# Redistribution of the hi/lo product tiles over the engines, with deeper z and split rings and the transposed-embedding staging buffer placed inside `last`

A Trainium2 kernel in raw Bass, reviewed for correctness before it was run.

## The reference

~~~python
import numpy as np
import jax
import jax.numpy as jnp
def _softmax(x, axis=-1):
    return jax.nn.softmax(x, axis=axis)
def _gelu(x):
    return jax.nn.gelu(x, approximate=True)
def _silu(x):
    return jax.nn.silu(x)
def _sigmoid(x):
    return jax.nn.sigmoid(x)
def _layernorm(x, axis=-1, eps=1e-05):
    m = jnp.mean(x, axis=axis, keepdims=True)
    v = jnp.var(x, axis=axis, keepdims=True)
    return (x - m) / jnp.sqrt(v + eps)
def _scatter_add(tgt, idx, src, axis=0):
    return tgt.at[idx].add(src)
def _segment_sum(src, seg, n):
    return jax.ops.segment_sum(src, seg, n)
kernel_name = 'mk_dlrm_tower_d1_rec_r8_4abdee'
def setup_inputs(seed: int=0):
    np.random.seed(seed)
    _w = jnp.asarray
    def _rec_inputs():
        import jax
        import jax.numpy as jnp
        _tk = jax.random.key(seed)
        dense_ctx = jax.random.normal(jax.random.fold_in(_tk, 190), (1024, 16), jnp.float32)
        ids = jnp.stack([jax.random.randint(jax.random.fold_in(_tk, 200 + f), (1024,), 0, v, jnp.int32) for f, v in enumerate([125000, 1000, 1250, 12500, 1000, 12500, 125000, 1000, 125000, 125000, 12500, 12500, 1000, 125000, 1250, 1250, 12500, 125000, 125000, 1250, 1000, 12500, 125000, 1250, 12500, 125000, 12500, 1000, 1000, 125000, 1250, 12500, 125000, 1250, 1250, 12500, 1250, 1250, 125000])], axis=1)
        tbl_0 = 0.05 * jax.random.normal(jax.random.fold_in(_tk, 500 + 0), (125000, 16), jnp.float32)
        tbl_1 = 0.05 * jax.random.normal(jax.random.fold_in(_tk, 500 + 1), (1000, 16), jnp.float32)
        tbl_2 = 0.05 * jax.random.normal(jax.random.fold_in(_tk, 500 + 2), (1250, 16), jnp.float32)
        tbl_3 = 0.05 * jax.random.normal(jax.random.fold_in(_tk, 500 + 3), (12500, 16), jnp.float32)
        tbl_4 = 0.05 * jax.random.normal(jax.random.fold_in(_tk, 500 + 4), (1000, 16), jnp.float32)
        tbl_5 = 0.05 * jax.random.normal(jax.random.fold_in(_tk, 500 + 5), (12500, 16), jnp.float32)
        tbl_6 = 0.05 * jax.random.normal(jax.random.fold_in(_tk, 500 + 6), (125000, 16), jnp.float32)
        tbl_7 = 0.05 * jax.random.normal(jax.random.fold_in(_tk, 500 + 7), (1000, 16), jnp.float32)
        tbl_8 = 0.05 * jax.random.normal(jax.random.fold_in(_tk, 500 + 8), (125000, 16), jnp.float32)
        tbl_9 = 0.05 * jax.random.normal(jax.random.fold_in(_tk, 500 + 9), (125000, 16), jnp.float32)
        tbl_10 = 0.05 * jax.random.normal(jax.random.fold_in(_tk, 500 + 10), (12500, 16), jnp.float32)
        tbl_11 = 0.05 * jax.random.normal(jax.random.fold_in(_tk, 500 + 11), (12500, 16), jnp.float32)
        tbl_12 = 0.05 * jax.random.normal(jax.random.fold_in(_tk, 500 + 12), (1000, 16), jnp.float32)
        tbl_13 = 0.05 * jax.random.normal(jax.random.fold_in(_tk, 500 + 13), (125000, 16), jnp.float32)
        tbl_14 = 0.05 * jax.random.normal(jax.random.fold_in(_tk, 500 + 14), (1250, 16), jnp.float32)
        tbl_15 = 0.05 * jax.random.normal(jax.random.fold_in(_tk, 500 + 15), (1250, 16), jnp.float32)
        tbl_16 = 0.05 * jax.random.normal(jax.random.fold_in(_tk, 500 + 16), (12500, 16), jnp.float32)
        tbl_17 = 0.05 * jax.random.normal(jax.random.fold_in(_tk, 500 + 17), (125000, 16), jnp.float32)
        tbl_18 = 0.05 * jax.random.normal(jax.random.fold_in(_tk, 500 + 18), (125000, 16), jnp.float32)
        tbl_19 = 0.05 * jax.random.normal(jax.random.fold_in(_tk, 500 + 19), (1250, 16), jnp.float32)
        tbl_20 = 0.05 * jax.random.normal(jax.random.fold_in(_tk, 500 + 20), (1000, 16), jnp.float32)
        tbl_21 = 0.05 * jax.random.normal(jax.random.fold_in(_tk, 500 + 21), (12500, 16), jnp.float32)
        tbl_22 = 0.05 * jax.random.normal(jax.random.fold_in(_tk, 500 + 22), (125000, 16), jnp.float32)
        tbl_23 = 0.05 * jax.random.normal(jax.random.fold_in(_tk, 500 + 23), (1250, 16), jnp.float32)
        tbl_24 = 0.05 * jax.random.normal(jax.random.fold_in(_tk, 500 + 24), (12500, 16), jnp.float32)
        tbl_25 = 0.05 * jax.random.normal(jax.random.fold_in(_tk, 500 + 25), (125000, 16), jnp.float32)
        tbl_26 = 0.05 * jax.random.normal(jax.random.fold_in(_tk, 500 + 26), (12500, 16), jnp.float32)
        tbl_27 = 0.05 * jax.random.normal(jax.random.fold_in(_tk, 500 + 27), (1000, 16), jnp.float32)
        tbl_28 = 0.05 * jax.random.normal(jax.random.fold_in(_tk, 500 + 28), (1000, 16), jnp.float32)
        tbl_29 = 0.05 * jax.random.normal(jax.random.fold_in(_tk, 500 + 29), (125000, 16), jnp.float32)
        tbl_30 = 0.05 * jax.random.normal(jax.random.fold_in(_tk, 500 + 30), (1250, 16), jnp.float32)
        tbl_31 = 0.05 * jax.random.normal(jax.random.fold_in(_tk, 500 + 31), (12500, 16), jnp.float32)
        tbl_32 = 0.05 * jax.random.normal(jax.random.fold_in(_tk, 500 + 32), (125000, 16), jnp.float32)
        tbl_33 = 0.05 * jax.random.normal(jax.random.fold_in(_tk, 500 + 33), (1250, 16), jnp.float32)
        tbl_34 = 0.05 * jax.random.normal(jax.random.fold_in(_tk, 500 + 34), (1250, 16), jnp.float32)
        tbl_35 = 0.05 * jax.random.normal(jax.random.fold_in(_tk, 500 + 35), (12500, 16), jnp.float32)
        tbl_36 = 0.05 * jax.random.normal(jax.random.fold_in(_tk, 500 + 36), (1250, 16), jnp.float32)
        tbl_37 = 0.05 * jax.random.normal(jax.random.fold_in(_tk, 500 + 37), (1250, 16), jnp.float32)
        tbl_38 = 0.05 * jax.random.normal(jax.random.fold_in(_tk, 500 + 38), (125000, 16), jnp.float32)
        _rk = jax.random.fold_in(_tk, 7)
        W_top1 = 0.0606339 * jax.random.normal(jax.random.fold_in(_tk, 801), (272, 512), jnp.float32)
        W_top2 = 0.0441942 * jax.random.normal(jax.random.fold_in(_tk, 802), (512, 256), jnp.float32)
        W_top3 = 0.0625 * jax.random.normal(jax.random.fold_in(_tk, 803), (256, 1), jnp.float32)
        b_top1 = jnp.zeros((512,), jnp.float32)
        b_top2 = jnp.zeros((256,), jnp.float32)
        return (dense_ctx, ids, tbl_0, tbl_1, tbl_2, tbl_3, tbl_4, tbl_5, tbl_6, tbl_7, tbl_8, tbl_9, tbl_10, tbl_11, tbl_12, tbl_13, tbl_14, tbl_15, tbl_16, tbl_17, tbl_18, tbl_19, tbl_20, tbl_21, tbl_22, tbl_23, tbl_24, tbl_25, tbl_26, tbl_27, tbl_28, tbl_29, tbl_30, tbl_31, tbl_32, tbl_33, tbl_34, tbl_35, tbl_36, tbl_37, tbl_38, W_top1, b_top1, W_top2, b_top2, W_top3)
    dense_ctx, ids, tbl_0, tbl_1, tbl_2, tbl_3, tbl_4, tbl_5, tbl_6, tbl_7, tbl_8, tbl_9, tbl_10, tbl_11, tbl_12, tbl_13, tbl_14, tbl_15, tbl_16, tbl_17, tbl_18, tbl_19, tbl_20, tbl_21, tbl_22, tbl_23, tbl_24, tbl_25, tbl_26, tbl_27, tbl_28, tbl_29, tbl_30, tbl_31, tbl_32, tbl_33, tbl_34, tbl_35, tbl_36, tbl_37, tbl_38, W_top1, b_top1, W_top2, b_top2, W_top3 = _rec_inputs()
    def _L0_rec_setup():
        import jax, jax.numpy as jnp
        import numpy as np
        B, F, D = (1024, 39, 16)
        HIDDEN = [128, 128, 128]
        def _cin(x, Ws, bs):
            F0 = x.shape[1]
            h = x
            outs = []
            n = len(Ws)
            for i, (W, b) in enumerate(zip(Ws, bs)):
                L = W.shape[-1]
                Fk = h.shape[1]
                Wr = W.reshape(F0, Fk, L)
                z = jnp.einsum('bfd,bgd->bfgd', x, h)
                cur = jax.nn.relu(jnp.einsum('bfgd,fgl->bld', z, Wr) + b[None, :, None])
                if i != n - 1:
                    h = cur[:, :L // 2]
                    direct = cur[:, L // 2:]
                else:
                    direct = cur
                outs.append(direct)
            return jnp.concatenate(outs, axis=1).sum(-1)
        key = jax.random.key(seed)
        ks = jax.random.split(key, 8)
        x = jax.random.normal(ks[0], (B, F, D), dtype=jnp.float32)
        field_nums = [F]
        Ws, bs = ([], [])
        for i, L in enumerate(HIDDEN):
            fan_in = field_nums[0] * field_nums[-1]
            lim = np.sqrt(6.0 / fan_in)
            Ws.append(jax.random.uniform(ks[1 + i], (fan_in, L), jnp.float32, -lim, lim))
            bs.append(jnp.zeros((L,), jnp.float32))
            field_nums.append(L // 2)
        return {'x': x, 'W0': Ws[0], 'W1': Ws[1], 'W2': Ws[2], 'b0': bs[0], 'b1': bs[1], 'b2': bs[2]}
    _L0_rec_all = _L0_rec_setup()
    _L0_rec_in = {k: v for k, v in _L0_rec_all.items() if k in ('W0', 'W1', 'W2', 'b0', 'b1', 'b2')}
    del _L0_rec_all
    return {'dense_ctx': dense_ctx, 'ids': ids, 'tbl_0': tbl_0, 'tbl_1': tbl_1, 'tbl_2': tbl_2, 'tbl_3': tbl_3, 'tbl_4': tbl_4, 'tbl_5': tbl_5, 'tbl_6': tbl_6, 'tbl_7': tbl_7, 'tbl_8': tbl_8, 'tbl_9': tbl_9, 'tbl_10': tbl_10, 'tbl_11': tbl_11, 'tbl_12': tbl_12, 'tbl_13': tbl_13, 'tbl_14': tbl_14, 'tbl_15': tbl_15, 'tbl_16': tbl_16, 'tbl_17': tbl_17, 'tbl_18': tbl_18, 'tbl_19': tbl_19, 'tbl_20': tbl_20, 'tbl_21': tbl_21, 'tbl_22': tbl_22, 'tbl_23': tbl_23, 'tbl_24': tbl_24, 'tbl_25': tbl_25, 'tbl_26': tbl_26, 'tbl_27': tbl_27, 'tbl_28': tbl_28, 'tbl_29': tbl_29, 'tbl_30': tbl_30, 'tbl_31': tbl_31, 'tbl_32': tbl_32, 'tbl_33': tbl_33, 'tbl_34': tbl_34, 'tbl_35': tbl_35, 'tbl_36': tbl_36, 'tbl_37': tbl_37, 'tbl_38': tbl_38, 'W_top1': W_top1, 'b_top1': b_top1, 'W_top2': W_top2, 'b_top2': b_top2, 'W_top3': W_top3, 'L0_rec_W0': _L0_rec_in['W0'], 'L0_rec_W1': _L0_rec_in['W1'], 'L0_rec_W2': _L0_rec_in['W2'], 'L0_rec_b0': _L0_rec_in['b0'], 'L0_rec_b1': _L0_rec_in['b1'], 'L0_rec_b2': _L0_rec_in['b2']}
def reference(dense_ctx, ids, tbl_0, tbl_1, tbl_2, tbl_3, tbl_4, tbl_5, tbl_6, tbl_7, tbl_8, tbl_9, tbl_10, tbl_11, tbl_12, tbl_13, tbl_14, tbl_15, tbl_16, tbl_17, tbl_18, tbl_19, tbl_20, tbl_21, tbl_22, tbl_23, tbl_24, tbl_25, tbl_26, tbl_27, tbl_28, tbl_29, tbl_30, tbl_31, tbl_32, tbl_33, tbl_34, tbl_35, tbl_36, tbl_37, tbl_38, W_top1, b_top1, W_top2, b_top2, W_top3, L0_rec_W0, L0_rec_W1, L0_rec_W2, L0_rec_b0, L0_rec_b1, L0_rec_b2):
    import jax
    import jax.numpy as jnp
    def _L0_rec_ref(x, W0, W1, W2, b0, b1, b2):
        import jax, jax.numpy as jnp
        import numpy as np
        B, F, D = (1024, 39, 16)
        HIDDEN = [128, 128, 128]
        def _cin(x, Ws, bs):
            F0 = x.shape[1]
            h = x
            outs = []
            n = len(Ws)
            for i, (W, b) in enumerate(zip(Ws, bs)):
                L = W.shape[-1]
                Fk = h.shape[1]
                Wr = W.reshape(F0, Fk, L)
                z = jnp.einsum('bfd,bgd->bfgd', x, h)
                cur = jax.nn.relu(jnp.einsum('bfgd,fgl->bld', z, Wr) + b[None, :, None])
                if i != n - 1:
                    h = cur[:, :L // 2]
                    direct = cur[:, L // 2:]
                else:
                    direct = cur
                outs.append(direct)
            return jnp.concatenate(outs, axis=1).sum(-1)
        return _cin(x, [W0, W1, W2], [b0, b1, b2])
    e = jnp.stack([tbl_0[ids[:, 0]], tbl_1[ids[:, 1]], tbl_2[ids[:, 2]], tbl_3[ids[:, 3]], tbl_4[ids[:, 4]], tbl_5[ids[:, 5]], tbl_6[ids[:, 6]], tbl_7[ids[:, 7]], tbl_8[ids[:, 8]], tbl_9[ids[:, 9]], tbl_10[ids[:, 10]], tbl_11[ids[:, 11]], tbl_12[ids[:, 12]], tbl_13[ids[:, 13]], tbl_14[ids[:, 14]], tbl_15[ids[:, 15]], tbl_16[ids[:, 16]], tbl_17[ids[:, 17]], tbl_18[ids[:, 18]], tbl_19[ids[:, 19]], tbl_20[ids[:, 20]], tbl_21[ids[:, 21]], tbl_22[ids[:, 22]], tbl_23[ids[:, 23]], tbl_24[ids[:, 24]], tbl_25[ids[:, 25]], tbl_26[ids[:, 26]], tbl_27[ids[:, 27]], tbl_28[ids[:, 28]], tbl_29[ids[:, 29]], tbl_30[ids[:, 30]], tbl_31[ids[:, 31]], tbl_32[ids[:, 32]], tbl_33[ids[:, 33]], tbl_34[ids[:, 34]], tbl_35[ids[:, 35]], tbl_36[ids[:, 36]], tbl_37[ids[:, 37]], tbl_38[ids[:, 38]]], axis=1)
    z = _L0_rec_ref(e, L0_rec_W0, L0_rec_W1, L0_rec_W2, L0_rec_b0, L0_rec_b1, L0_rec_b2)
    z = z.reshape(z.shape[0], -1)
    h = jnp.concatenate([z, dense_ctx], axis=1)
    h = jnp.maximum(h @ W_top1 + b_top1, 0.0)
    h = jnp.maximum(h @ W_top2 + b_top2, 0.0)
    y = h @ W_top3
    return y
_drawn_inputs = setup_inputs
def setup_inputs(seed=0):
    import zlib
    import numpy as np
    out = dict(_drawn_inputs(seed))
    spreads = {'b_top1': (0.0, 2.0),
     'b_top2': (0.0, 2.0),
     'L0_rec_b0': (0.0, 0.333),
     'L0_rec_b1': (0.0, 0.48),
     'L0_rec_b2': (0.0, 0.8)}
    factors = {'tbl_0': 8.0,
     'tbl_1': 8.0,
     'tbl_2': 8.0,
     'tbl_3': 8.0,
     'tbl_4': 8.0,
     'tbl_5': 8.0,
     'tbl_6': 8.0,
     'tbl_7': 8.0,
     'tbl_8': 8.0,
     'tbl_9': 8.0,
     'tbl_10': 8.0,
     'tbl_11': 8.0,
     'tbl_12': 8.0,
     'tbl_13': 8.0,
     'tbl_14': 8.0,
     'tbl_15': 8.0,
     'tbl_16': 8.0,
     'tbl_17': 8.0,
     'tbl_18': 8.0,
     'tbl_19': 8.0,
     'tbl_20': 8.0,
     'tbl_21': 8.0,
     'tbl_22': 8.0,
     'tbl_23': 8.0,
     'tbl_24': 8.0,
     'tbl_25': 8.0,
     'tbl_26': 8.0,
     'tbl_27': 8.0,
     'tbl_28': 8.0,
     'tbl_29': 8.0,
     'tbl_30': 8.0,
     'tbl_31': 8.0,
     'tbl_32': 8.0,
     'tbl_33': 8.0,
     'tbl_34': 8.0,
     'tbl_35': 8.0,
     'tbl_36': 8.0,
     'tbl_37': 8.0,
     'tbl_38': 8.0,
     'L0_rec_W0': 8.0,
     'L0_rec_W1': 5.651,
     'L0_rec_W2': 4.837,
     'dense_ctx': 8.0}
    for name, (base, spread) in spreads.items():
        noise = np.random.default_rng([zlib.crc32(name.encode()), seed]).standard_normal(out[name].shape)
        drawn = base * np.exp(spread * noise) if base else spread * noise
        out[name] = jnp.asarray(drawn.astype(out[name].dtype))
    for name, factor in factors.items():
        out[name] = (out[name] * factor).astype(out[name].dtype)
    return out
~~~

## The kernel before

This version passed the check below.

~~~python
from contextlib import ExitStack
import concourse.bass as bass
from concourse import mybir
F32 = mybir.dt.float32
I32 = mybir.dt.int32
U32 = mybir.dt.uint32
ALU = mybir.AluOpType
ACT = mybir.ActivationFunctionType
AX = mybir.AxisListType
P = 128
B, F, D, L = 1024, 39, 16, 128
H = L // 2
NB = B // P
HD = D // 2
N = HD * P
BK = 512
NBK = N // BK
NST = 2 * NB
K = 3
SH = (F + 1) // 2
T0 = -(-SH // K)
R0 = K * F
XR = F + T0 * K - 1
T1 = -(-F // 2)
DN = 16
M1, M2 = 512, 256
F32R = mybir.dt.float32r
KINDS0 = "FDFFDFF"
KINDS1 = "".join("G" if t % 2 == 0 else "D" if t % 6 == 3 else "F" for t in range(T1))
KINDS = {0: KINDS0, 1: KINDS1, 2: KINDS1}
ROUND = T0 + 2 * T1
PAIR = 2 * ROUND
HEAD = T0 + T1
ROUND_KINDS = KINDS[0] + KINDS[2] + KINDS[1]
HEAD_KINDS = KINDS[0] + KINDS[1]
PAIR_KINDS = ROUND_KINDS + ROUND_KINDS
LAST_KINDS = ROUND_KINDS + KINDS[2]
RING = 4
SPLIT_RING = 3
XS_RING = 3
LAG_SUB = 2
LAG_READ = 3
def kind(kinds, i):
    return kinds[i] if i >= 0 else HEAD_KINDS[i + HEAD]
def splits(kinds, i, which="DG"):
    if i >= 0:
        return sum(k in which for k in kinds[:i + 1])
    return -sum(k in which for k in HEAD_KINDS[i + 1 + HEAD:])
def total(which, j):
    return sum(k in which for k in HEAD_KINDS) + j * sum(k in which for k in PAIR_KINDS)
def slot(i):
    return i % RING if i >= 0 else (PAIR + i) % RING
def split_slot(kinds, i):
    n = splits(kinds, i) - 1
    return n % SPLIT_RING if n >= 0 else (splits(PAIR_KINDS, PAIR - 1) + n) % SPLIT_RING
def before(i):
    m = i - 1
    while slot(m) != slot(i):
        m -= 1
    return m
def split_before(kinds, i):
    m = i - 1
    while m >= -HEAD and (kind(kinds, m) == "F" or split_slot(kinds, m) != split_slot(kinds, i)):
        m -= 1
    return m if m >= -HEAD else None
def start(j):
    return HEAD + PAIR * j
def rows1(t):
    return P if 2 * t + 1 < F else H
def which_tile(kinds, i):
    if i < 0:
        i += HEAD
        return (0, i) if i < T0 else (1, i - T0)
    if kinds is LAST_KINDS and i >= ROUND:
        return 2, i - ROUND
    i %= ROUND
    return (0, i) if i < T0 else (2, i - T0) if i < T0 + T1 else (1, i - T0 - T1)
def cin_tower(nc, dense, ids, tables, w_top1, b_top1, w_top2, b_top2, w_top3, w0, w1, w2, b0, b1, b2, out):
    xT = nc.dram_tensor("xT", [NB, 2, XR, N], F32, kind="Internal").ap()
    w0_cols = nc.dram_tensor("w0_cols", [F, XR, L], F32, kind="Internal").ap()
    w0_rows = nc.dram_tensor("w0_rows", [XR, F, L], F32, kind="Internal").ap()
    with ExitStack() as ctx:
        def sb(name, shape, dt=F32):
            return ctx.enter_context(nc.sbuf_tensor(name, shape, dt))
        def sem(name):
            return ctx.enter_context(nc.semaphore(name))
        curA, curB, h1, h2 = [ctx.enter_context(nc.psum_tensor(n, [P, N], F32)) for n in ("curA", "curB", "h1", "h2")]
        ident = sb("ident", [P, P])
        idx = sb("idx", [P, F], I32)
        emb = sb("emb", [P, F * D])
        dn = sb("dn", [P, NB, DN])
        xc = sb("xc", [F, N])
        xk = sb("xk", [R0, N])
        xs = sb("xs", [R0, XS_RING, N])
        xr = sb("xr", [P, T1, N])
        z = sb("z", [P, RING, N])
        zh = sb("zh", [P, SPLIT_RING, N], F32R)
        zl = sb("zl", [P, SPLIT_RING, N], F32R)
        direct = sb("direct", [P, N])
        last = sb("last", [P, N])
        zA = sb("zA", [P, B])
        zB = sb("zB", [P, B])
        sumA = sb("sumA", [P, P])
        sumB = sb("sumB", [P, P])
        bias0 = sb("bias0", [P, 1])
        bias1 = sb("bias1", [P, 1])
        bias2 = sb("bias2", [P, 1])
        bt1 = sb("bt1", [P, M1 // P])
        bt2 = sb("bt2", [P, M2 // P])
        wt3 = sb("wt3", [P, M2 // P])
        wf = {n: sb(f"wf{n}", [P, KINDS[n].count("F"), L]) for n in KINDS}
        wh = {n: sb(f"wh{n}", [P, len(KINDS[n]) - KINDS[n].count("F"), L], F32R) for n in KINDS}
        wl = {n: sb(f"wl{n}", [P, len(KINDS[n]) - KINDS[n].count("F"), L], F32R) for n in KINDS}
        def full_at(n, t):
            return KINDS[n][:t].count("F")
        def split_at(n, t):
            return t - full_at(n, t)
        per = N // L
        stage = {0: xr[:, 0:1, :].rearrange("p a (t l) -> p (a t) l", l=L)[:, 0:T0, :],
                 1: xr[:, 2:2 + -(-T1 // per), :].rearrange("p a (t l) -> p (a t) l", l=L)[:, 0:T1, :],
                 2: xr[:, 5:5 + -(-T1 // per), :].rearrange("p a (t l) -> p (a t) l", l=L)[:, 0:T1, :]}
        w0t = xr[:, 1:2, :].rearrange("p a (t l) -> p (a t) l", l=L)[:, 0:T0, :]
        emb1 = zB[:, 0:F * D]
        hid1 = xr[:, 0:M1 // P, :]
        hid2 = xr[:, 4:4 + M2 // P, :]
        y = xr[0:1, 6, :]
        wA = xr[:, 7, 0:M1]
        wB = xr[:, 7, M1:2 * M1]
        wC = xr[0:DN, 8, 0:M1]
        wt2 = xr[:, 9, :].rearrange("p (k n) -> p k n", n=M2)
        zC = xr[0:DN, 10, :]
        TOP_SLOTS = 11
        ident_zeroed = sem("ident_zeroed")
        ident_ready = sem("ident_ready")
        idx_loaded = sem("idx_loaded")
        gathered = sem("gathered")
        emb_copied = sem("emb_copied")
        small_loaded = sem("small_loaded")
        weights_loaded = sem("weights_loaded")
        w0_copied = sem("w0_copied")
        w0_zeroed = sem("w0_zeroed")
        w0_loaded = sem("w0_loaded")
        w0_summed = sem("w0_summed")
        w_hi = sem("w_hi")
        w_lo = sem("w_lo")
        transposed = sem("transposed")
        xc_copied = sem("xc_copied")
        xT_written = [sem(f"xT_written{h}") for h in range(2)]
        xk_loaded = sem("xk_loaded")
        xs_loaded = [sem(f"xs_loaded{r}") for r in range(XS_RING)]
        xr_loaded = [sem(f"xr_loaded{q}") for q in range(T1 // 2)]
        z_ready = sem("z_ready")
        hi_ready = sem("hi_ready")
        lo_dve = sem("lo_dve")
        lo_pool = sem("lo_pool")
        z_used = sem("z_used")
        read0 = sem("read0")
        read1 = sem("read1")
        read2 = sem("read2")
        sum_done = sem("sum_done")
        add_done = sem("add_done")
        top_loaded = sem("top_loaded")
        dense_turned = sem("dense_turned")
        dense_copied = sem("dense_copied")
        top_done = sem("top_done")
        top_read = sem("top_read")
        out_written = sem("out_written")
        block = ctx.enter_context(nc.Block())
        @block.gpsimd
        def _(pool):
            def load_ids(b):
                pool.dma_start(idx[:, :], ids[bass.ds(b * P, P), :]).then_inc(idx_loaded, 16)
            def gather(f, to):
                nc.gpsimd.indirect_dma_start(
                    out=to[:, f * D:(f + 1) * D], out_offset=None, in_=tables[f],
                    in_offset=bass.IndirectOffsetOnAxis(ap=idx[:, f:f + 1].bitcast(U32), axis=0),
                ).then_inc(gathered, 16)
            def subtract(kinds, j, i):
                if kind(kinds, i) == "G":
                    r = rows1(which_tile(kinds, i)[1])
                    q = split_slot(kinds, i)
                    pool.wait_ge(hi_ready, total("DG", j) + splits(kinds, i))
                    nc.gpsimd.tensor_tensor(zl[0:r, q, :], z[0:r, slot(i), :], zh[0:r, q, :],
                                            ALU.subtract).then_inc(lo_pool, 1)
            load_ids(0)
            nc.gpsimd.memset(ident[:], 1.0).then_inc(ident_zeroed, 1)
            pool.wait_ge(idx_loaded, 16)
            for f in range(F):
                gather(f, emb)
            pool.wait_ge(ident_zeroed, 1)
            nc.gpsimd.affine_select(out=ident[:], in_=ident[:], compare_op=ALU.is_equal, fill=0.0, base=0,
                                    pattern=[[-1, P]], channel_multiplier=1).then_inc(ident_ready, 1)
            pool.wait_ge(gathered, 16 * F)
            load_ids(1)
            pool.wait_ge(idx_loaded, 32)
            f = 0
            while f < F - T1:
                gather(f, emb1)
                f += 1
            for i in range(-HEAD, 0):
                if i >= -T1:
                    gather(f, emb1)
                    f += 1
                subtract(PAIR_KINDS, 0, i)
            def turn(kinds, j, gathers):
                f = 0
                first, step = 22, (PAIR - 26) / F
                for i in range(len(kinds)):
                    subtract(kinds, j, i)
                    if gathers and i == first:
                        pool.wait_ge(gathered, 16 * F * (j + 2))
                        pool.wait_ge(transposed, 4 * (j + 2))
                        load_ids(j + 2)
                    if gathers and i == first + 1:
                        pool.wait_ge(idx_loaded, 16 * (j + 3))
                        pool.nop(nofuse=True)
                    while gathers and f < F and i >= first + 1 + f * step:
                        gather(f, emb)
                        f += 1
                assert not gathers or f == F
            with pool.Fori(0, NB - 2) as j:
                turn(PAIR_KINDS, j, True)
            turn(PAIR_KINDS, NB - 2, False)
            turn(LAST_KINDS, NB - 1, False)
        @block.sync
        def _(sp):
            w0v = w0.rearrange("(f g) l -> f g l", f=F)
            sp.dma_start(w0_cols[:, 0:F, :], w0v).then_inc(w0_copied, 16)
            sp.dma_start(w0_cols[:, F:XR, :], w0v[:, 0:XR - F, :]).then_inc(w0_copied, 16)
            sp.dma_start(w0_rows[0:F, :, :], w0v).then_inc(w0_copied, 16)
            sp.dma_start(w0_rows[F:XR, :, :], w0v[0:XR - F, :, :]).then_inc(w0_copied, 16)
            full = P * (T1 - 1)
            for w, n, cols in ((w1, 1, ((0, H, H), (H, 0, H))), (w2, 2, ((0, 0, L),))):
                for to, fr, m in cols:
                    sp.dma_start(stage[n][:, 0:T1 - 1, to:to + m],
                                 w[0:full, fr:fr + m].rearrange("(t p) l -> p t l", p=P)).then_inc(weights_loaded, 16)
                    sp.dma_start(stage[n][0:H, T1 - 1, to:to + m],
                                 w[full:full + H, fr:fr + m]).then_inc(weights_loaded, 16)
            with nc.allow_non_contiguous_dma(reason="a few small columns"):
                sp.dma_start(bias0[:, :], b0.rearrange("(l o) -> l o", o=1)).then_inc(small_loaded, 16)
                b1v = b1.rearrange("(l o) -> l o", o=1)
                sp.dma_start(bias1[0:H, :], b1v[H:L, :]).then_inc(small_loaded, 16)
                sp.dma_start(bias1[H:L, :], b1v[0:H, :]).then_inc(small_loaded, 16)
                sp.dma_start(bias2[:, :], b2.rearrange("(l o) -> l o", o=1)).then_inc(small_loaded, 16)
                sp.dma_start(bt1[:, :], b_top1.rearrange("(m p) -> p m", p=P)).then_inc(small_loaded, 16)
                sp.dma_start(bt2[:, :], b_top2.rearrange("(m p) -> p m", p=P)).then_inc(small_loaded, 16)
                sp.dma_start(wt3[:, :], w_top3.rearrange("(m p) o -> p (m o)", p=P)).then_inc(small_loaded, 16)
                sp.dma_start(dn[:, :, :], dense.rearrange("(j p) c -> p j c", p=P)).then_inc(small_loaded, 16)
            sp.wait_ge(w0_copied, 64)
            sp.wait_ge(w0_zeroed, 1)
            for t in range(T0):
                for k in range(K):
                    s = K * t + k
                    if s < SH:
                        cols = bass.AP(w0_cols.tensor, s * L, [[(XR + 1) * L, F], [1, L]])
                        sp.dma_start(stage[0][k:R0:K, t, :], cols).then_inc(w0_loaded, 16)
                    if 0 < s < SH:
                        rows = bass.AP(w0_rows.tensor, s * F * L, [[(F + 1) * L, F], [1, L]])
                        sp.dma_start(w0t[k:R0:K, t, :], rows).then_inc(w0_loaded, 16)
            def load_xk(b, half):
                for k in range(K):
                    src = bass.AP(xT.tensor, (2 * b + half) * XR * N, [[N, F], [1, N]])
                    sp.dma_start(xk[k:R0:K, :], src).then_inc(xk_loaded, 16)
            def load_xs(t, b, half):
                for k in range(K):
                    src = bass.AP(xT.tensor, ((2 * b + half) * XR + K * t + k) * N, [[N, F], [1, N]])
                    sp.dma_start(xs[k:R0:K, t % XS_RING, :], src).then_inc(xs_loaded[t % XS_RING], 16)
            def load_xr(q, b, half):
                for par in range(2):
                    n = 2 if 4 * q + 2 + par < F else 1
                    src = bass.AP(xT.tensor, ((2 * b + half) * XR + 4 * q + par) * N, [[0, H], [2 * N, n], [1, N]])
                    sp.dma_start(xr[par * H:par * H + H, 2 * q:2 * q + n, :], src).then_inc(xr_loaded[q], 16)
            def first_xs(b, half):
                load_xk(b, half)
                for t in range(XS_RING):
                    load_xs(t, b, half)
            def round_loads(s, j, i, b, half, b2, half2):
                for t in range(XS_RING, T0):
                    sp.wait_ge(z_ready, start(j) + i + t - XS_RING + 1)
                    load_xs(t, b, half)
                for q in range(T1 // 2):
                    sp.wait_ge(z_ready, start(j) + i + T0 + 2 * q + 2)
                    load_xr(q, b, half)
                if b2 is not None:
                    sp.wait_ge(xT_written[half2], 32 * (b2 + 1))
                    first_xs(b2, half2)
            sp.wait_ge(xT_written[0], 32)
            first_xs(0, 0)
            sp.wait_ge(w_lo, sum(len(k) - k.count("F") for k in KINDS.values()))
            sp.wait_ge(w_hi, sum(len(k) for k in KINDS.values()))
            for t in range(XS_RING, T0):
                sp.wait_ge(z_ready, t - XS_RING + 1)
                load_xs(t, 0, 0)
                load_xr(t - XS_RING, 0, 0)
            for q in range(T0 - XS_RING, T1 // 2):
                load_xr(q, 0, 0)
            sp.wait_ge(z_ready, T0)
            sp.wait_ge(xT_written[1], 32)
            first_xs(0, 1)
            with sp.Fori(0, NB - 1) as j:
                round_loads(2 * j, j, 0, j, 1, j + 1, 0)
                round_loads(2 * j + 1, j, ROUND, j + 1, 0, j + 1, 1)
            round_loads(NST - 2, NB - 1, 0, NB - 1, 1, None, None)
            sp.wait_ge(z_ready, start(NB - 1) + ROUND + TOP_SLOTS)
            sp.dma_start(wA[0:H, :], w_top1[H:2 * H, :]).then_inc(top_loaded, 16)
            sp.dma_start(wA[H:P, :], w_top1[0:H, :]).then_inc(top_loaded, 16)
            sp.dma_start(wB[:, :], w_top1[P:2 * P, :]).then_inc(top_loaded, 16)
            sp.dma_start(wC[:, :], w_top1[2 * P:2 * P + DN, :]).then_inc(top_loaded, 16)
            sp.dma_start(wt2[:, :, :], w_top2.rearrange("(k p) n -> p k n", p=P)).then_inc(top_loaded, 16)
            sp.wait_ge(top_read, 14)
            sp.dma_start(out.rearrange("b o -> o b"), y).then_inc(out_written, 16)
            sp.wait_ge(out_written, 16)
        @block.vector
        def _(dve):
            nc.vector.memset(xr[:, 0:2, :], 0.0).then_inc(w0_zeroed, 1)
            def weight_lo(n, t, m):
                dve.wait_ge(w_hi, m + 1)
                dst, q = wl[n], split_at(n, t)
                nc.vector.tensor_tensor(dst[:, q, :], stage[n][:, t, :], wh[n][:, q, :], ALU.subtract).then_inc(w_lo, 1)
            dve.wait_ge(w0_loaded, 16 * (2 * SH - 1))
            nc.vector.tensor_tensor(stage[0], stage[0], w0t, ALU.add).then_inc(w0_summed, 1)
            m = 0
            for n in (1, 2, 0):
                for t in range(len(KINDS[n])):
                    if KINDS[n][t] != "F":
                        weight_lo(n, t, m)
                    m += 1
            def product(kinds, j, i, s):
                n, t = which_tile(kinds, i)
                m = before(i)
                if m >= -HEAD and kind(kinds, m) == "G":
                    dve.wait_ge(lo_pool, total("G", j) + splits(kinds, m, "G"))
                if m >= -HEAD and kind(kinds, m) == "D":
                    dve.wait_ge(lo_dve, total("D", j) + splits(kinds, m, "D"))
                if m >= -HEAD and kind(kinds, m) == "F":
                    dve.wait_ge(z_used, start(j) + m + 1)
                if n == 0:
                    if t == 0:
                        dve.wait_ge(xk_loaded, 16 * K * (s + 1))
                    r, loads = t % XS_RING, len(range(t % XS_RING, T0, XS_RING))
                    dve.wait_ge(xs_loaded[r], 16 * K * (loads * s + t // XS_RING + 1))
                    nc.vector.tensor_tensor(z[0:R0, slot(i), :], xk[:, :], xs[:, r, :], ALU.mult).then_inc(z_ready, 1)
                else:
                    if t == 0 and n == 1:
                        dve.wait_ge(read0, 3 * (s + 1))
                    if t == 0 and n == 2:
                        dve.wait_ge(read1, 3 * (s + 1))
                    if t % 2 == 0 and n == 1:
                        dve.wait_ge(xr_loaded[t // 2], 32 * (s + 1))
                    r, h = rows1(t), h1 if n == 1 else h2
                    nc.vector.tensor_tensor(z[0:r, slot(i), :], xr[0:r, t, :], h[0:r, :], ALU.mult).then_inc(z_ready, 1)
            def subtract(kinds, j, i):
                if i >= -HEAD and kind(kinds, i) == "D":
                    n, t = which_tile(kinds, i)
                    r = R0 if n == 0 else rows1(t)
                    q = split_slot(kinds, i)
                    dve.wait_ge(hi_ready, total("DG", j) + splits(kinds, i))
                    nc.vector.tensor_tensor(zl[0:r, q, :], z[0:r, slot(i), :], zh[0:r, q, :],
                                            ALU.subtract).then_inc(lo_dve, 1)
            def sum_d(src, s, half, b, which, total_, part):
                dst = total_[:, bass.ds(b * P, P)]
                nc.vector.tensor_reduce(part[:] if half else dst, src[:].rearrange("p (d b) -> p b d", d=HD),
                                        AX.X, ALU.add).then_inc(sum_done, 1)
                if half:
                    dve.wait_ge(sum_done, 2 * s + 1 + which)
                    nc.vector.tensor_tensor(dst, dst, part[:], ALU.add).then_inc(add_done, 1)
            def round_(kinds, s, j, i0, b, half):
                for u in range(ROUND):
                    i = i0 + u
                    if u == T0:
                        dve.wait_ge(read1, 3 * (s + 1))
                        sum_d(direct, s, half, b, 0, zA, sumA)
                    if u == T0 + T1 + 8:
                        dve.wait_ge(read2, s + 1)
                        sum_d(last, s, half, b, 1, zB, sumB)
                    product(kinds, j, i, s if T0 <= u < T0 + T1 else s + 1)
                    subtract(kinds, j, i - LAG_SUB)
            for i in range(-HEAD, 0):
                product(PAIR_KINDS, 0, i, 0)
                subtract(PAIR_KINDS, 0, i - LAG_SUB)
            with dve.Fori(0, NB - 1) as j:
                round_(PAIR_KINDS, 2 * j, j, 0, j, 0)
                round_(PAIR_KINDS, 2 * j + 1, j, ROUND, j, 1)
            round_(LAST_KINDS, NST - 2, NB - 1, 0, NB - 1, 0)
            for i in range(ROUND, ROUND + T1 + LAG_SUB):
                if i < ROUND + T1:
                    product(LAST_KINDS, NB - 1, i, NST - 1)
                subtract(LAST_KINDS, NB - 1, i - LAG_SUB)
            dve.wait_ge(read1, 3 * NST)
            sum_d(direct, NST - 1, 1, NB - 1, 0, zA, sumA)
            dve.wait_ge(read2, NST)
            sum_d(last, NST - 1, 1, NB - 1, 1, zB, sumB)
        @block.scalar
        def _(act):
            def weight_hi(n, t):
                if KINDS[n][t] == "F":
                    dst = wf[n][:, full_at(n, t), :]
                else:
                    dst = wh[n][:, split_at(n, t), :]
                r = P if n == 0 else rows1(t)
                nc.scalar.activation(dst[0:r, :], stage[n][0:r, t, :], ACT.Copy).then_inc(w_hi, 1)
            act.wait_ge(weights_loaded, 16 * 6)
            for n in (1, 2, 0):
                if n == 0:
                    act.wait_ge(w0_summed, 1)
                for t in range(len(KINDS[n])):
                    weight_hi(n, t)
            def hi(kinds, j, i):
                if kind(kinds, i) != "F":
                    n, t = which_tile(kinds, i)
                    r = R0 if n == 0 else rows1(t)
                    act.wait_ge(z_ready, start(j) + i + 1)
                    m = split_before(kinds, i)
                    if m is not None:
                        act.wait_ge(z_used, start(j) + m + 1)
                    nc.scalar.activation(zh[0:r, split_slot(kinds, i), :], z[0:r, slot(i), :],
                                         ACT.Copy).then_inc(hi_ready, 1)
            def copy_xc(b, half, cur):
                if half == 1:
                    act.wait_ge(xT_written[0], 32 * (b + 1))
                elif b is not 0:
                    act.wait_ge(xT_written[1], 32 * b)
                for r in range(2):
                    act.wait_ge(transposed, 4 * b + 2 * half + r + 1)
                    nc.scalar.activation(xc[:, r * BK:(r + 1) * BK], cur[0:F, r * BK:(r + 1) * BK],
                                         ACT.Copy).then_inc(xc_copied, 1)
                act.wait_ge(xc_copied, 4 * b + 2 * half + 2)
                to = xT[bass.ds(b, 1), half, :, :].rearrange("o f c -> (o f) c")
                act.dma_start(to[0:F, :], xc[:, :]).then_inc(xT_written[half], 16)
                act.dma_start(to[F:XR, :], xc[0:XR - F, :]).then_inc(xT_written[half], 16)
            def relu(dst, src, bias, done):
                nc.scalar.activation(dst, src, ACT.Relu, bias=bias).then_inc(done, 1)
            def take0(s, cur):
                relu(h1[0:H, :], cur[0:H, :], bias0[0:H, :], read0)
                relu(h1[H:P, :], cur[0:H, :], bias0[0:H, :], read0)
                if s is not 0:
                    act.wait_ge(sum_done, 2 * s - 1)
                relu(direct[H:P, :], cur[H:P, :], bias0[H:P, :], read0)
            def take1(cur):
                relu(h2[0:H, :], cur[H:P, :], bias1[H:P, :], read1)
                relu(h2[H:P, :], cur[H:P, :], bias1[H:P, :], read1)
                relu(direct[0:H, :], cur[0:H, :], bias1[0:H, :], read1)
            def take2(cur):
                relu(last[:, :], cur[:, :], bias2[:, :], read2)
            copy_xc(0, 0, curA)
            copy_xc(0, 1, curB)
            act.wait_ge(small_loaded, 16 * 8)
            for i in range(-HEAD, 0):
                hi(PAIR_KINDS, 0, i)
                if i == -T1 - 1:
                    act.wait_ge(z_used, T0)
                    take0(0, curA)
            act.wait_ge(gathered, 2 * 16 * F)
            act.wait_ge(transposed, 4)
            nc.scalar.activation(emb[:, :], emb1, ACT.Copy).then_inc(emb_copied, 1)
            def round_(kinds, s, j, i0, cur, other, b_next):
                for u in range(ROUND):
                    i = i0 + u
                    hi(kinds, j, i)
                    if u == LAG_READ - 1:
                        act.wait_ge(z_used, start(j) + i0)
                        take1(other)
                    if u == T0 - 1 + LAG_READ:
                        act.wait_ge(z_used, start(j) + i0 + T0)
                        take0(s + 1, cur)
                    if b_next is not None and u in (T0 + 7, T0 + 13):
                        copy_xc(b_next, int(u == T0 + 13), cur)
                    if u == T0 + T1 - 1 + LAG_READ:
                        act.wait_ge(z_used, start(j) + i0 + T0 + T1)
                        take2(other)
            with act.Fori(0, NB - 1) as j:
                round_(PAIR_KINDS, 2 * j, j, 0, curA, curB, j + 1)
                round_(PAIR_KINDS, 2 * j + 1, j, ROUND, curB, curA, None)
            j = NB - 1
            round_(LAST_KINDS, NST - 2, j, 0, curA, curB, None)
            act.wait_ge(z_used, start(j) + ROUND)
            take1(curA)
            for i in range(ROUND, ROUND + T1):
                hi(LAST_KINDS, j, i)
                if i == ROUND + 16:
                    act.wait_ge(dense_turned, 1)
                    nc.scalar.activation(zC, h1[0:DN, :], ACT.Copy).then_inc(dense_copied, 1)
            act.wait_ge(z_used, start(j) + ROUND + T1)
            take2(curB)
            ps = (h1, curA, h2, curB)
            g = 0
            for n in range(NBK):
                for m in range(M1 // P):
                    act.wait_ge(top_done, g + 1)
                    relu(hid1[:, m, n * BK:(n + 1) * BK], ps[g // 2][:, (g % 2) * BK:(g % 2 + 1) * BK],
                         bt1[:, m:m + 1], top_read)
                    g += 1
            for n in range(NBK):
                for m in range(M2 // P):
                    act.wait_ge(top_done, g + 1)
                    relu(hid2[:, m, n * BK:(n + 1) * BK], ps[(g % 8) // 2][:, (g % 2) * BK:(g % 2 + 1) * BK],
                         bt2[:, m:m + 1], top_read)
                    g += 1
            for n in range(NBK):
                act.wait_ge(top_done, g + 1)
                nc.scalar.activation(y[:, n * BK:(n + 1) * BK], ps[(g % 8) // 2][0:1, (g % 2) * BK:(g % 2 + 1) * BK],
                                     ACT.Copy).then_inc(top_read, 1)
                g += 1
        @block.tensor
        def _(pe):
            def transposes(half, cur):
                ev = emb[:, :].rearrange("p (f d) -> p f d", d=D)
                for r in range(2):
                    for c in range(4):
                        mm = nc.tensor.transpose(cur[0:F, r * BK + c * P:r * BK + (c + 1) * P],
                                                 ev[:, :, HD * half + 4 * r + c], ident[:, :])
                    mm.then_inc(transposed, 1)
            def contract(kinds, j, i, cur, tiles):
                n, t = which_tile(kinds, i)
                r = R0 if n == 0 else rows1(t)
                first, stop = t == 0, t == tiles - 1
                def passes(w, v, start_, stop_):
                    for b in range(NBK):
                        mm = nc.tensor.matmul(cur[:, b * BK:(b + 1) * BK], w[0:r, :], v[0:r, b * BK:(b + 1) * BK],
                                              start=start_, stop=stop_)
                    return mm
                if kind(kinds, i) == "F":
                    pe.wait_ge(z_ready, start(j) + i + 1)
                    mm = passes(wf[n][:, full_at(n, t), :], z[:, slot(i), :], first, stop)
                else:
                    q, w = split_slot(kinds, i), split_at(n, t)
                    pe.wait_ge(hi_ready, total("DG", j) + splits(kinds, i))
                    passes(wl[n][:, w, :], zh[:, q, :], first, False)
                    passes(wh[n][:, w, :], zh[:, q, :], False, False)
                    lo = lo_dve if kind(kinds, i) == "D" else lo_pool
                    pe.wait_ge(lo, total(kind(kinds, i), j) + splits(kinds, i, kind(kinds, i)))
                    mm = passes(wh[n][:, w, :], zl[:, q, :], False, stop)
                mm.then_inc(z_used, 1)
            pe.wait_ge(ident_ready, 1)
            pe.wait_ge(gathered, 16 * F)
            transposes(0, curA)
            transposes(1, curB)
            pe.wait_ge(w_hi, sum(len(k) for k in KINDS.values()))
            pe.wait_ge(w_lo, sum(len(k) - k.count("F") for k in KINDS.values()))
            pe.wait_ge(xc_copied, 4)
            for i in range(-HEAD, 0):
                if i < -T1:
                    contract(PAIR_KINDS, 0, i, curA, T0)
                else:
                    contract(PAIR_KINDS, 0, i, curB, T1)
            def round_(kinds, s, j, i0, cur, other, b_next):
                if s is not 0:
                    pe.wait_ge(read2, s)
                for u in range(T0):
                    contract(kinds, j, i0 + u, cur, T0)
                pe.wait_ge(read1, 3 * (s + 1))
                for u in range(T0, T0 + T1):
                    contract(kinds, j, i0 + u, other, T1)
                    if b_next is not None and u == T0 + 4:
                        pe.wait_ge(read0, 3 * (s + 2))
                        pe.wait_ge(emb_copied, 1)
                        pe.wait_ge(gathered, 16 * F * (b_next + 1))
                        pe.nop(nofuse=True)
                        transposes(0, cur)
                    if b_next is not None and u == T0 + 10:
                        pe.wait_ge(xc_copied, 4 * b_next + 2)
                        pe.nop(nofuse=True)
                        transposes(1, cur)
                pe.wait_ge(read0, 3 * (s + 2))
                if b_next is not None:
                    pe.wait_ge(xc_copied, 4 * b_next + 4)
                for u in range(T0 + T1, ROUND):
                    contract(kinds, j, i0 + u, cur, T1)
            with pe.Fori(0, NB - 1) as j:
                round_(PAIR_KINDS, 2 * j, j, 0, curA, curB, j + 1)
                round_(PAIR_KINDS, 2 * j + 1, j, ROUND, curB, curA, None)
            j = NB - 1
            round_(LAST_KINDS, NST - 2, j, 0, curA, curB, None)
            pe.wait_ge(read2, NST - 1)
            for i in range(ROUND, ROUND + T1):
                contract(LAST_KINDS, j, i, curB, T1)
                if i == ROUND + 13:
                    for c in range(NB):
                        mm = nc.tensor.transpose(h1[0:DN, c * P:(c + 1) * P], dn[:, c, :], ident[:, :])
                    mm.then_inc(dense_turned, 1)
            ps = (h1, curA, h2, curB)
            def bank(g):
                return ps[(g % 8) // 2][:, (g % 2) * BK:(g % 2 + 1) * BK]
            pe.wait_ge(top_loaded, 16 * 5)
            pe.wait_ge(dense_copied, 1)
            pe.wait_ge(read1, 3 * NST)
            pe.wait_ge(add_done, 2 * NB - 2)
            g = 0
            for n in range(NBK):
                if n == 1:
                    pe.wait_ge(read2, NST)
                    pe.wait_ge(add_done, 2 * NB)
                for m in range(M1 // P):
                    parts = ((wA, zA), (wB, zB), (wC, zC))
                    for q, (w, v) in enumerate(parts):
                        mm = nc.tensor.matmul(bank(g), w[:, m * P:(m + 1) * P], v[:, n * BK:(n + 1) * BK],
                                              start=(q == 0), stop=(q == len(parts) - 1))
                    mm.then_inc(top_done, 1)
                    g += 1
            for n in range(NBK):
                pe.wait_ge(top_read, (n + 1) * (M1 // P))
                for m in range(M2 // P):
                    if g - 8 >= (n + 1) * (M1 // P):
                        pe.wait_ge(top_read, g - 7)
                    for q in range(M1 // P):
                        mm = nc.tensor.matmul(bank(g), wt2[:, q, m * P:(m + 1) * P], hid1[:, q, n * BK:(n + 1) * BK],
                                              start=(q == 0), stop=(q == M1 // P - 1))
                    mm.then_inc(top_done, 1)
                    g += 1
            for n in range(NBK):
                pe.wait_ge(top_read, NBK * M1 // P + (n + 1) * (M2 // P))
                for q in range(M2 // P):
                    mm = nc.tensor.matmul(bank(g)[0:1, :], wt3[:, q:q + 1], hid2[:, q, n * BK:(n + 1) * BK],
                                          start=(q == 0), stop=(q == M2 // P - 1))
                mm.then_inc(top_done, 1)
                g += 1
_TBL = [f"tbl_{f}" for f in range(F)]
_INS = (["dense_ctx", "ids"] + _TBL + ["W_top1", "b_top1", "W_top2", "b_top2", "W_top3"]
        + ["L0_rec_W0", "L0_rec_W1", "L0_rec_W2", "L0_rec_b0", "L0_rec_b1", "L0_rec_b2"])
def kernel(**inputs):
    import numpy as _np
    import concourse.bacc as _bacc
    from concourse import mybir as _mybir
    from concourse.bass_utils import run_bass_kernel_spmd as _run
    nc = _bacc.Bacc("TRN2", target_bir_lowering=False, num_devices=1)
    arrays, aps = {}, {}
    for name in _INS:
        a = _np.ascontiguousarray(inputs[name])
        arrays[f"in_{name}_dram"] = a
        aps[name] = nc.dram_tensor(f"in_{name}_dram", a.shape, _mybir.dt.from_np(a.dtype), kind="ExternalInput").ap()
    out = nc.dram_tensor("out_0_dram", (B, 1), F32, kind="ExternalOutput").ap()
    args = [aps["dense_ctx"], aps["ids"], [aps[n] for n in _TBL]] + [aps[n] for n in _INS[2 + F:]]
    cin_tower(nc, *args, out)
    r = _run(nc, [arrays], core_ids=[0])
    return r.results[0]["out_0_dram"]
~~~

## The change

The change gives the first CIN layer two more split tiles, with two `z - zh` subtractions there on GpSimd, and thins out the split tiles of the other two layers, so that VectorE, GpSimd and TensorE carry a more even load. `RING` grows to 5 and `SPLIT_RING` to 4, so that products and splits can run further ahead of the matmuls. `xc` becomes a view of `last` to pay for the extra SBUF. The VectorE head and tail flush their pending subtractions before a product that must wait for the previous layer's relu.

~~~diff
--- before.py
+++ after.py
@@ -24,20 +24,20 @@
 T1 = -(-F // 2)
 DN = 16
 M1, M2 = 512, 256
 F32R = mybir.dt.float32r
-KINDS0 = "FDFFDFF"
-KINDS1 = "".join("G" if t % 2 == 0 else "D" if t % 6 == 3 else "F" for t in range(T1))
+KINDS0 = "FDFGFDG"
+KINDS1 = "GFDFGFGFDFGFGDFGFDGF"
 KINDS = {0: KINDS0, 1: KINDS1, 2: KINDS1}
 ROUND = T0 + 2 * T1
 PAIR = 2 * ROUND
 HEAD = T0 + T1
 ROUND_KINDS = KINDS[0] + KINDS[2] + KINDS[1]
 HEAD_KINDS = KINDS[0] + KINDS[1]
 PAIR_KINDS = ROUND_KINDS + ROUND_KINDS
 LAST_KINDS = ROUND_KINDS + KINDS[2]
-RING = 4
-SPLIT_RING = 3
+RING = 5
+SPLIT_RING = 4
 XS_RING = 3
 LAG_SUB = 2
 LAG_READ = 3
 def kind(kinds, i):
@@ -88,17 +88,17 @@
         ident = sb("ident", [P, P])
         idx = sb("idx", [P, F], I32)
         emb = sb("emb", [P, F * D])
         dn = sb("dn", [P, NB, DN])
-        xc = sb("xc", [F, N])
         xk = sb("xk", [R0, N])
         xs = sb("xs", [R0, XS_RING, N])
         xr = sb("xr", [P, T1, N])
         z = sb("z", [P, RING, N])
         zh = sb("zh", [P, SPLIT_RING, N], F32R)
         zl = sb("zl", [P, SPLIT_RING, N], F32R)
         direct = sb("direct", [P, N])
         last = sb("last", [P, N])
+        xc = last[0:F, :]
         zA = sb("zA", [P, B])
         zB = sb("zB", [P, B])
         sumA = sb("sumA", [P, P])
         sumB = sb("sumB", [P, P])
@@ -176,9 +176,10 @@
                     in_offset=bass.IndirectOffsetOnAxis(ap=idx[:, f:f + 1].bitcast(U32), axis=0),
                 ).then_inc(gathered, 16)
             def subtract(kinds, j, i):
                 if kind(kinds, i) == "G":
-                    r = rows1(which_tile(kinds, i)[1])
+                    n, t = which_tile(kinds, i)
+                    r = R0 if n == 0 else rows1(t)
                     q = split_slot(kinds, i)
                     pool.wait_ge(hi_ready, total("DG", j) + splits(kinds, i))
                     nc.gpsimd.tensor_tensor(zl[0:r, q, :], z[0:r, slot(i), :], zh[0:r, q, :],
                                             ALU.subtract).then_inc(lo_pool, 1)
@@ -193,15 +194,14 @@
             pool.wait_ge(gathered, 16 * F)
             load_ids(1)
             pool.wait_ge(idx_loaded, 32)
             f = 0
-            while f < F - T1:
+            while f < F - HEAD:
                 gather(f, emb1)
                 f += 1
             for i in range(-HEAD, 0):
-                if i >= -T1:
-                    gather(f, emb1)
-                    f += 1
+                gather(f, emb1)
+                f += 1
                 subtract(PAIR_KINDS, 0, i)
             def turn(kinds, j, gathers):
                 f = 0
                 first, step = 22, (PAIR - 26) / F
@@ -374,19 +374,28 @@
                         dve.wait_ge(read2, s + 1)
                         sum_d(last, s, half, b, 1, zB, sumB)
                     product(kinds, j, i, s if T0 <= u < T0 + T1 else s + 1)
                     subtract(kinds, j, i - LAG_SUB)
-            for i in range(-HEAD, 0):
+            for i in range(-HEAD, -T1):
                 product(PAIR_KINDS, 0, i, 0)
                 subtract(PAIR_KINDS, 0, i - LAG_SUB)
+            for i in range(-T1 - LAG_SUB, -T1):
+                subtract(PAIR_KINDS, 0, i)
+            for i in range(-T1, 0):
+                product(PAIR_KINDS, 0, i, 0)
+                if i - LAG_SUB >= -T1:
+                    subtract(PAIR_KINDS, 0, i - LAG_SUB)
             with dve.Fori(0, NB - 1) as j:
                 round_(PAIR_KINDS, 2 * j, j, 0, j, 0)
                 round_(PAIR_KINDS, 2 * j + 1, j, ROUND, j, 1)
             round_(LAST_KINDS, NST - 2, NB - 1, 0, NB - 1, 0)
+            for i in range(ROUND - LAG_SUB, ROUND):
+                subtract(LAST_KINDS, NB - 1, i)
             for i in range(ROUND, ROUND + T1 + LAG_SUB):
                 if i < ROUND + T1:
                     product(LAST_KINDS, NB - 1, i, NST - 1)
-                subtract(LAST_KINDS, NB - 1, i - LAG_SUB)
+                if i - LAG_SUB >= ROUND:
+                    subtract(LAST_KINDS, NB - 1, i - LAG_SUB)
             dve.wait_ge(read1, 3 * NST)
             sum_d(direct, NST - 1, 1, NB - 1, 0, zA, sumA)
             dve.wait_ge(read2, NST)
             sum_d(last, NST - 1, 1, NB - 1, 1, zB, sumB)
@@ -439,9 +448,11 @@
             def take1(cur):
                 relu(h2[0:H, :], cur[H:P, :], bias1[H:P, :], read1)
                 relu(h2[H:P, :], cur[H:P, :], bias1[H:P, :], read1)
                 relu(direct[0:H, :], cur[0:H, :], bias1[0:H, :], read1)
-            def take2(cur):
+            def take2(cur, b=None):
+                if b is not None:
+                    act.wait_ge(xT_written[1], 32 * (b + 1))
                 relu(last[:, :], cur[:, :], bias2[:, :], read2)
             copy_xc(0, 0, curA)
             copy_xc(0, 1, curB)
             act.wait_ge(small_loaded, 16 * 8)
@@ -466,9 +477,9 @@
                     if b_next is not None and u in (T0 + 7, T0 + 13):
                         copy_xc(b_next, int(u == T0 + 13), cur)
                     if u == T0 + T1 - 1 + LAG_READ:
                         act.wait_ge(z_used, start(j) + i0 + T0 + T1)
-                        take2(other)
+                        take2(other, b_next)
             with act.Fori(0, NB - 1) as j:
                 round_(PAIR_KINDS, 2 * j, j, 0, curA, curB, j + 1)
                 round_(PAIR_KINDS, 2 * j + 1, j, ROUND, curB, curA, None)
             j = NB - 1
~~~

## The check

The check is the build for the chip, then a run in the instruction-level simulator with its race detector on. The run must end, and the outputs must be finite and agree with the reference within bounds. The ways it can end:

A. it passes
B. a data race: two accesses to the same memory (SBUF, PSUM or DRAM) that nothing orders, a PSUM bank conflict among them
C. a semaphore race: a wait that different increments can meet, or an increment or clear that is not ordered with a wait and can change what the wait sees
D. deadlock or hang: instructions wait on each other for ever, whether the build finds the cycle, the simulator stops, or the run times out
E. NaN or inf turns up in an output or on the way
F. wrong values: finite, but they differ from the reference by more than the check allows
G. a read of memory that was never written or still holds another tile's data, or an access out of bounds
H. the build refuses the kernel: no space, an operand or instruction that the hardware rules do not allow, or a check of the builder such as low-precision accumulation
I. the chip stops the program with an error

## The review, before the run

**Tile counts.** The new `KINDS0` has 7 letters: 3 F, 2 D, 2 G. `KINDS1` has 20: 9 F, 4 D, 7 G. Splits are 15 in the head, 26 per round and 52 per pair. `total` and `splits` derive every wait from these strings, so increments and waits move together. `w_lo` reaches 11+11+4 = 26, which is the sum that SP and PE wait for. Tile t=19, whose upper 64 rows are never written, is still F, so `weight_lo` never reads its unwritten rows.

**z ring.** PAIR % 5 is 4, so the ring skips a slot at the trip boundary. `before` searches by slot: tiles 0, 1, 2, 3 follow -4, -3, -2, -1, and tile 4 follows -5. The shortest distance is 4. A D tile's subtraction is issued no later than just after the product two places later, so `lo_dve` is always produced earlier in VectorE program order than the product that waits on it. All these references stay within the last 20 head entries, where `HEAD_KINDS` and the pair's tail agree.

**Split ring.** 52 % 4 is 0, so slots continue cleanly across trips. `hi` waits `z_used` of the tile four splits back. Both subtractors wait on `hi_ready`, so `zl` inherits that order, including where DVE and Pool alternate on one slot.

**Deadlock at the layer changes.** This is the sharpest place. `KINDS0[5]` is D, head index -22. With a lag of 2 its subtraction would follow `product(-20)`, which waits `read0`, which needs `z_used` 7 and therefore that same subtraction. The added flush loop issues -22 before `product(-20)`, which closes the cycle.

In a round, the D at u=5 is subtracted after product(7). That product needs `read1`, which depends only on contracts before i0. The D at u=24 is subtracted after product(26), before product(27) waits `read0`. The last two letters of `KINDS1` are G and F, so nothing is pending when a round ends. In the tail, the dense transposes follow contract(60), now D. It needs product(62), which needs only `lo_pool` of tile 57, while ScalarE does not block until 63.

**`xc` inside `last`.** This place deserves the least trust.
- DMA read, then relu write: `take2` waits `xT_written[1]` at 32*(b+1). That count is reached once both DMAs of `copy_xc(b, 1)` have landed. `copy_xc(b, 1)` already waited for the half-0 DMAs.
- VectorE read, then copy write: `copy_xc` at u=14 follows `take0(s + 1)` at u=9, which waits `sum_done` ≥ 2s+1. `sum_d(last, s-1)` makes it 2s, so the read is finished.
- relu write, then VectorE read: `sum_d` waits `read2`, and `take2` overwrites all 128 partitions, so no embedding data remains.
- Rounds with `b_next` None leave no copy in flight. The final `take2` is ordered through `z_used`, as before.

**GpSimd.** `subtract` now takes R0 = 117 rows for layer 0, matching `product`, `hi` and `contract`. The GPSIMD reference in the Trainium skill says each core works on its own 16 partitions, so a partial count from partition 0 crosses no core. Head gathers are 12 + 27 = 39. The `idx` and `emb` waits are unchanged.

**Space.** z, zh and zl add 12 KiB, `xc` returns 4 KiB and the weights shrink by 1 KiB. The total is about 210,060 bytes per partition. The Trainium skill's SBUF page gives about 208 KiB usable, 212,992 bytes. It fits with almost 3 KB over for alignment.

**PSUM and numerics.** The waits on `read0`, `read1`, `read2` and `xc_copied` that guard curA, curB, h1 and h2 are untouched. Start and stop flags are correct when layer 0 ends in a split tile, since the third pass carries `stop`. The three-pass hi/lo scheme is the one that already passed, applied to slightly fewer tiles in layers 1 and 2.

Chances: A 0.90, B 0.03, C 0.01, D 0.02, E 0.005, F 0.01, G 0.005, H 0.015, I 0.005.
Forecast: A

## The result

The version passed the check.

## An earlier try

An earlier version of this change deadlocked:

~~~text
DeadlockException: Deadlock detected!
simulate(): machine quiescent with 44 timeline(s) still parked — deadlock:
  core 0 I-1543: parked on SemWait { wait: SyncWait { sync_type: semaphore, id: 136, ant_name: Some("read0"), wait_mode: sem_ge_imm, wait_value: Some(3), wait_reg: None }, receive_overhead_ns: 11 }
  core 0 I-242: parked on SemWait { wait: SyncWait { sync_type: semaphore, id: 132, ant_name: Some("hi_ready"), wait_mode: sem_ge_imm, wait_value: Some(5), wait_reg: None }, receive_overhead_ns: 35 }
  core 0 I-244: parked on DeviceAcquire { device: Engine { engine: Pool, component: WAIT_STAGE }, role: OTHER, parts: DeviceParts { mask: 65535, mode: 0 } }
  core 0 I-2470: parked on SemWait { wait: SyncWait { sync_type: semaphore, id: 135, ant_name: Some("z_used"), wait_mode: sem_ge_imm, wait_value: Some(7), wait_reg: None }, receive_overhead_ns: 8 }
  core 0 I-2471: parked on DeviceAcquire { device: Engine { engine: Activation, component: WAIT_STAGE }, role: OTHER, parts: DeviceParts { mask: 65535, mode: 0 } }
  core 0 I-2472: parked on DeviceAcquire { device: Engine { engine: Activation, component: WAIT_STAGE }, role: OTHER, parts: DeviceParts { mask: 65535, mode: 0 } }
[cut]
~~~

From that version to this one:

~~~diff
--- before.py
+++ after.py
@@ -375,17 +375,26 @@
                         sum_d(last, s, half, b, 1, zB, sumB)
                     product(kinds, j, i, s if T0 <= u < T0 + T1 else s + 1)
                     subtract(kinds, j, i - LAG_SUB)
-            for i in range(-HEAD, 0):
+            for i in range(-HEAD, -T1):
                 product(PAIR_KINDS, 0, i, 0)
                 subtract(PAIR_KINDS, 0, i - LAG_SUB)
+            for i in range(-T1 - LAG_SUB, -T1):
+                subtract(PAIR_KINDS, 0, i)
+            for i in range(-T1, 0):
+                product(PAIR_KINDS, 0, i, 0)
+                if i - LAG_SUB >= -T1:
+                    subtract(PAIR_KINDS, 0, i - LAG_SUB)
             with dve.Fori(0, NB - 1) as j:
                 round_(PAIR_KINDS, 2 * j, j, 0, j, 0)
                 round_(PAIR_KINDS, 2 * j + 1, j, ROUND, j, 1)
             round_(LAST_KINDS, NST - 2, NB - 1, 0, NB - 1, 0)
+            for i in range(ROUND - LAG_SUB, ROUND):
+                subtract(LAST_KINDS, NB - 1, i)
             for i in range(ROUND, ROUND + T1 + LAG_SUB):
                 if i < ROUND + T1:
                     product(LAST_KINDS, NB - 1, i, NST - 1)
-                subtract(LAST_KINDS, NB - 1, i - LAG_SUB)
+                if i - LAG_SUB >= ROUND:
+                    subtract(LAST_KINDS, NB - 1, i - LAG_SUB)
             dve.wait_ge(read1, 3 * NST)
             sum_d(direct, NST - 1, 1, NB - 1, 0, zA, sumA)
             dve.wait_ge(read2, NST)
~~~

## Which parts matter

Each of these was run through the same check:

- the change without its part at lines 28 to 39 (from `KINDS0 = "FDFFDFF"`) of the kernel before: passed the check
- the change without its part at lines 92 to 101 (from `xc = sb("xc", [F, N])`) of the kernel before: was refused by the build ("AssertionError: ran out of SBUF while allocating tensor wl2 (dt.float32r[128, 11, 128]); need 5632B, have 4160B (base=225184, top=229344) /   line 644, in kernel: cin_tower(nc, *args, out) /   line 113, in cin_tower: wl = {n: sb(f"wl{n}", [P, len(KINDS[n]) - KINDS[n].count("F"), L], F32R) for n in KINDS}")
- the change without its part at lines 443 to 470 (from `def take2(cur):`) of the kernel before: failed with a data race ("RaceCondition: Single-core race (core 0) / WRITE(last) without proper synchronization with prior op READ(last) that updates xT_written1 to 48, but this WRITE only waited on xT_written1 >= 32. The prior op is SDMA packets on HWDGE queue of Activation (qActDynamicHW) engines 0,1,2,3,4,5,6,7,8,9,10,11,12 (#6 on engine 0). / Prior Instruction I-2647 : ACT DMACopy out=[dt.float32@xT_set:R[Activation_tmp_2645][[1024, 39], [1, 1024]], R64[Activation_bcreg1_lo:Activation_bcreg1_hi]] in=[dt.float32@last_set:[[1024, 39], [1, 1024]], R64[Activation_bcreg1_lo:Activa")

## Why

**VectorE order at the first layer change.** The earlier try decides this one. `KINDS0[5]` is D, at index -22 of the head. In that try, the VectorE head loop issued `product(-20)` and only then `subtract(-22)`.

- The waiter comes first in VectorE code. `product(-20)` is layer 1, t == 0, and runs `dve.wait_ge(read0, 3 * (s + 1))`, which is 3. The dump shows `read0` with `wait_value: Some(3)`.
- The holder, `subtract(-22)`, stands behind that wait and gives the second `lo_dve`.
- `read0` comes from `take0(0, curA)`, behind `act.wait_ge(z_used, T0)`. The dump shows `z_used` with `wait_value: Some(7)`.
- The seventh `z_used` needs `contract` of index -22 on TensorE, whose third pass waits for the second `lo_dve`. TensorE's own line is not among those shown. This link is read from the code.
- GpSimd's `hi_ready` wait of 5 fits. Layer 0 has four split tiles, and the fifth split is head tile -20, not yet made.

The new line `for i in range(-T1 - LAG_SUB, -T1):` covers -22 and -21, so the holder now stands before the waiter. The guard `if i - LAG_SUB >= -T1:` keeps `subtract(-22)` from being issued twice. A second issue would raise `lo_dve` one too early and let TensorE read `zl` before it is written (not run). The old `KINDS0` had its last D at index 4, which was subtracted after `product(-21)`, so it met no such cycle.

The flush in the tail emits nothing. `KINDS1` ends in G and F, and VectorE's `subtract` acts only on D.

**`xc` inside `last`.** The run without the part at `take2` decides this one. In trip j = 0, `copy_xc(0, 1)` has taken `xT_written[1]` to 32, and the two DMAs of `copy_xc(1, 1)` take it to 48 and 64. The race names the read that reaches 48, against a write of `last` that had waited only for 32; by the code this is the relu of `take2`. That 32 comes from `copy_xc(1, 0)`. The line `act.wait_ge(xT_written[1], 32 * (b + 1))` waits for 64 there. `32 * b` would be that same weak wait. The second round of a pair passes `None` and needs no wait, because the first round's `take2` has already drained the copies.

The other direction is VectorE reading `last` before a copy overwrites it. `take0(s + 1)` waits `sum_done` at 2s+1, and `sum_d(last, s-1)` brought that count to 2s. This comes nine tiles into the round. The first copy comes at 14.

**Space.** Without the alias the build stops at `wl2`: `need 5632B, have 4160B`. The shortfall is 1472 bytes and `xc` takes 4096. By this arithmetic 2,624 bytes stay free, since `wl2` is allocated last.

**Kinds and rings.** The version with the old kind strings and old ring sizes passes too. So the alias, its wait and the moved gathers do not depend on the new split. With `RING` at 5, the shortest reuse distance is 4. A D subtraction comes no later than just after the product two places later, so a `lo_dve` wait for ring reuse is on a subtraction that stands earlier in VectorE order. The pair has 52 splits, a multiple of 4, so the split slots join cleanly over the trip edge.

**GpSimd rows.** `r = R0 if n == 0 else rows1(t)` gives 117 rows for layer 0. The old line would give 128 for t = 3, which touches `z` rows that `product` does not write (not run).

**Not settled.** No run shows the new rings without the new kinds, the tail flush alone left out, or whether the new balance is faster.

## On a chip

The pass leaves timing open: the Trainium skill's SBUF page says a VectorE instruction with two SBUF inputs contends with a GpSimd instruction that reads SBUF, so the layer-0 products and VectorE's own subtractions, which have two SBUF inputs, and the GpSimd subtractions can block each other. The products of the other two layers take one input from PSUM. Whether the chip's float32r rounding of the hi and lo parts matches the simulator's rests on nothing shown.

## The review in hindsight

The forecast of A was right. Two steps decided it, and the runs bear both out.

The first placed `subtract(-22)` against `product(-20)` in VectorE order and saw that "The added flush loop issues -22 before `product(-20)`, which closes the cycle". By this it means that the cycle is cut. The earlier try hung at exactly that `read0` wait.

The second counted that `take2` waits `xT_written[1]` at 32*(b+1), reached only after both DMAs. The run without that wait raced on the first of the two. The review named this area as the one deserving least trust, and it is one of the two places where a left-out piece is known to break the run.

The space estimate of "almost 3 KB over" is close to the 2,624 bytes that the refused build's numbers give. The review saw that nothing is pending at the end of a round but did not say that the tail flush therefore emits nothing. That does not affect the forecast.

## What to carry to other kernels

When work is moved between engines in a software-pipelined kernel, list for each wait at a phase change the lagged operations that stand behind it on the same engine, and check whether the awaited count needs one of them. A schedule table that only moves one letter can create such a cycle.

When one buffer is laid inside another, order each new pair of users by completion counts, the source reads of outgoing DMAs included. Wait for the last increment of the current transfer, not for a count left by the previous one.
